# A change to a kernel

A Trainium2 kernel in raw Bass. Each change is traced through the code before it is run; then its result is given, and at the end why.

## The inputs

From the reference program:

~~~python
kernel_name = 'mk_decoder_preln_d1_seqx_r4_5abea3'
~~~

The reference program's inputs, by name, type and shape:

~~~text
x: float32 [32, 128, 512]
ctx_2048: float32 [32, 128, 512]
L0_attn_Wq: float32 [512, 512]
L0_attn_bq: float32 [512]
L0_attn_Wk: float32 [512, 512]
L0_attn_bk: float32 [512]
L0_attn_Wv: float32 [512, 512]
L0_attn_bv: float32 [512]
L0_attn_Wo: float32 [512, 512]
L0_attn_bo: float32 [512]
L0_xattn_wq: float32 [512, 512]
L0_xattn_bq: float32 [512]
L0_xattn_wkv: float32 [1024, 512]
L0_xattn_bkv: float32 [1024]
L0_xattn_wp: float32 [512, 512]
L0_xattn_bp: float32 [512]
L0_ffn_router_w: float32 [64, 512]
L0_ffn_w_gate: float32 [64, 512, 192]
L0_ffn_w_up: float32 [64, 512, 192]
L0_ffn_w_down: float32 [64, 192, 512]
~~~

## The kernel

This version passes the check below. Parts that the changes do not touch are left out, as marked.

~~~python
from contextlib import ExitStack
import numpy as np
import concourse.bass as bass
from concourse import mybir
F32 = mybir.dt.float32
F32R = mybir.dt.float32r
BF16 = mybir.dt.bfloat16
U32 = mybir.dt.uint32
ALU = mybir.AluOpType
ACT = mybir.ActivationFunctionType
AX_X = mybir.AxisListType.X
P = 128
B = 32
D = 512
KT = D // P
H = 16
DH = D // H
NG = 4
GH = H // NG
VW = DH + 1
E = 64
# ... lines 22 to 27 left out
SLOTS = E * CAP
NOWHERE = 2 * SLOTS
SCALE = float(DH) ** -0.5
LN_EPS = 1e-5
ROUND = 1.5 * 2.0 ** 23
# ... lines 33 to 39 stand in the diff
def until(eng, semaphore, value):
    if not isinstance(value, int) or value > 0:
# ... lines 42 to 48 stand in the diff
    def sb(name, shape, dt=F32):
        return st.enter_context(nc.sbuf_tensor(name, shape, dt))
    def sem(name):
        return st.enter_context(nc.semaphore(name))
    with st:
        bank = st.enter_context(nc.psum_tensor("bank", [P, 8, 512], F32))
        def bank_bf16(b):
            return bank[:, b, :].bitcast(BF16)[:, 0:D]
        idf = sb("idf", [P, P])
        idb = sb("idb", [P, P], BF16)
        mask_add = sb("mask_add", [P, P], BF16)
        before = sb("before", [P, P], BF16)
# ... lines 61 to 68 left out
        xq_wT = sb("xq_wT", [P, KT, D], BF16)
        xp_wT = sb("xp_wT", [P, KT, D], BF16)
        xq_ws = sb("xq_ws", [P, KT])
        xp_ws = sb("xp_ws", [P, KT])
# ... lines 73 to 80 stand in the diff
        ctx_sb = sb("ctx_sb", [P, D])
        xn = sb("xn", [P, D])
        xT_hi = sb("xT_hi", [P, KT, P], F32R)
        xT_lo = sb("xT_lo", [P, KT, P], F32R)
        roped = sb("roped", [P, 2 * D])
        qT = sb("qT", [P, NG, P])
        kbd = sb("kbd", [P, NG, GH, P])
        v1 = sb("v1", [P, H, VW])
# ... lines 89 to 91 left out
        att = sb("att", [P, D])
# ... lines 93 to 95 left out
        cT_hi = sb("cT_hi", [P, KT, P], F32R)
        cT_lo = sb("cT_lo", [P, KT, P], F32R)
        xk_sb = sb("xk_sb", [P, D])
        xkbd = sb("xkbd", [P, NG, GH, P])
        xv1 = sb("xv1", [P, H, VW])
        xn2 = sb("xn2", [P, D])
# ... lines 102 to 113 stand in the diff
        chosen = sb("chosen", [P, E], BF16)
        chosen_before = sb("chosen_before", [P, E], BF16)
        slots = sb("slots", [P, TOPK], U32)
        SMALL_AT = [0]
# ... lines 118 to 122 left out
        x_amax, x_s, x_rs = cols(1), cols(1), cols(1)
        o_amax, o_s, o_rs = cols(1), cols(1), cols(1)
        sums = cols(H)
        xsums = cols(H)
# ... lines 127 to 130 left out
        s_const = sem("const_loaded")
        s_wload = [sem(f"weight_loaded_{k}") for k in range(2)]
        s_bload = sem("bias_loaded")
        d_wchain = sem("dve_setup_step")
        s_x_in, s_x_res, s_ctx = sem("x_in_loaded"), sem("x_res_loaded"), sem("ctx_loaded")
        s_x2_stored, s_scatter, s_filled = sem("x2_stored"), sem("rows_scattered"), sem("routed_filled")
        s_init, s_init2 = sem("pool_constants"), sem("fill_row_ready")
        s_wsplit, s_wprep, s_wT, s_wTr = sem("weights_split"), sem("weight_steps"), sem("weight_transposed"), sem("weight_transposes_read")
        p_xT, p_qk, p_v = sem("pe_xT"), sem("pe_qk"), sem("pe_v")
# ... lines 140 to 146 stand in the diff
        p_x3T, p_log, p_pos = sem("pe_x3T"), sem("pe_logits"), sem("pe_positions")
# ... lines 148 to 154 stand in the diff
        d_ln = {k: sem(f"dve_ln_{k}") for k in ln}
        d_xT, d_rope, d_qT = sem("dve_xT"), sem("dve_rope"), sem("dve_qT")
# ... lines 157 to 173 stand in the diff
            for name in ("q", "k", "v", "xk", "xv", "o"):
                W[name] = tuple(matrices.enter_context(nc.sbuf_tensor(f"w_{name}_{part}", [P, KT, D], F32R))
                                for part in ("hi", "lo"))
# ... lines 177 to 208 left out
        def _(sp):
            sp.dma_start(x_in[:, :], x[0]).then_inc(s_x_in, 16)
            for dst, src in ((idf, ident_f), (cos_sb, cos_t), (sin_sb, sin_t), (slot_base, slot0)):
                sp.dma_start(dst[:, :], src).then_inc(s_const, 16)
            for k, src in enumerate((causal, prior)):
                sp.dma_start(att[:, k * P:(k + 1) * P], src).then_inc(s_const, 16)
            sp.dma_start(xq_bs[:, :], xbq.rearrange("(g p) -> p g", p=P),
# ... lines 216 to 221 stand in the diff
                sp.dma_start(STAGE[n % 2][:, :, :], src.rearrange("(t p) n -> p t n", p=P)).then_inc(s_wload[n % 2], 16)
# ... lines 223 to 231 stand in the diff
                sp.dma_start(bias_f[:, 0:D], src.unsqueeze(0).to_broadcast([2, D])).then_inc(s_bload, 16)
            sp.wait_ge(s_init2, 2)
            empty = row[:, :]
            for c in range(4):
                sp.dma_start(routed.rearrange("(e p) c -> p e c", p=CAP)[:, c * 16:(c + 1) * 16, :],
                             empty.unsqueeze(1).to_broadcast([P, 16, ROW])).then_inc(s_filled, 16)
            sp.dma_start(out[B], row[:, 0:D]).then_inc(s_filled, 16)
# ... lines 239 to 248 stand in the diff
                    until(sp, d_x1, at["prev"])
                    sp.dma_start(x_res[:, :], x[at["i"]]).then_inc(s_x_res, 16)
                if with_cross:
                    until(sp, d_x2, at["x2"])
                    sp.dma_start(out[at["i_cross"]], x2[:, :]).then_inc(s_x2_stored, 16)
# ... lines 254 to 258 left out
            sp.wait_ge(p_y, B)
# ... lines 260 to 262 left out
            sp.wait_ge(s_x2_stored, 16 * B)
            sp.wait_ge(s_scatter, 16 * TOPK * B)
            def load_expert(n, e, k, first):
# ... lines 266 to 268 left out
                sp.dma_start(rows[k][:, :], routed_e[e][:, 0:D + 1]).then_inc(s_rows[k], 16)
                sp.dma_start(share[k][:, :], share_of(e), allow_slow_non_contiguous=True).then_inc(s_rows[k], 16)
# ... lines 271 to 277 left out
            sp.wait_ge(s_added, 16 * E)
        @block.tensor
        def _(pe):
            def turn(b, src, done):
                for t in range(KT):
                    last = pe.transpose(bank[:, b, t * P:(t + 1) * P], src[:, t * P:(t + 1) * P], idf[:, :])
                last.then_inc(done, 1)
            def turn_bf16(b, src, done):
# ... lines 286 to 297 stand in the diff
            def project_int8(b, src, w, done):
                for t in range(KT):
                    last = pe.matmul(bank[:, b, :], src[:, t, :], w[:, t, :], start=(t == 0), stop=(t == KT - 1))
                last.then_inc(done, 1)
            def scores(b, g, q, kb, causal_mask, done):
                last = pe.matmul(bank[:, b, :], q[:, g, :], kb[:, g, :, :].rearrange("p j t -> p (j t)"),
                                 start=True, stop=not causal_mask)
                if causal_mask:
                    last = pe.matmul(bank[:, b, :], idb[:, :], mask_add[:, :].unsqueeze(1).to_broadcast([P, GH, P]),
                                     start=False, stop=True)
                last.then_inc(done, 1)
            def turn_probs(b, g, done):
                for j in range(GH):
                    last = pe.transpose(bank[:, b, j * P:(j + 1) * P], probs[:, g, j * P:(j + 1) * P], idf[:, :])
                last.then_inc(done, 1)
            def weigh(b, g, vals, done):
                for j in range(GH):
                    h = g * GH + j
                    at = (h % 8) * VW
                    last = pe.matmul(bank[:, b, at:at + VW], probsT[:, g, j * P:(j + 1) * P], vals[:, h, :],
                                     start=True, stop=True)
                last.then_inc(done, 1)
# ... lines 320 to 325 left out
            def next_xT(ordinal):
                until(pe, d_ln["self"], nth(ordinal, 7, 7))
                until(pe, a_pT, nth(ordinal - 1, 4, 3))
                turn(0, xn, p_xT)
            def body(cur, with_self, with_cross, with_before, last_x):
                prev = cur - 1
                if with_self:
                    until(pe, a_xT, cur)
                    until(pe, d_xT, cur)
                    until(pe, a_xkbd, prev)
                    project(1, xT_hi, xT_lo, "q")
                    until(pe, d_att, nth(prev, 4, 4))
# ... lines 338 to 410 stand in the diff
                        turn_probs(SELF_BANK[g], g, p_pT)
                if with_cross:
                    until(pe, a_o8T, prev)
                    project_int8(7, xo8T, xp_wT, p_xp)
                if with_self:
                    for g in range(2, 4):
                        until(pe, a_exp, nth(cur, 4, g + 1))
                        turn_probs(SELF_BANK[g], g, p_pT)
# ... lines 419 to 441 stand in the diff
                    until(pe, d_aT, cur)
                    project(4, attT_hi, attT_lo, "o").then_inc(p_y, 1)
            pe.wait_ge(s_const, 16 * N_CONST)
            pe.wait_ge(s_init, 9)
            for n, (w8, bias_row) in enumerate(((0, None), (1, None))):
                pe.wait_ge(s_wprep, 6 + n + 1)
                src = roped[:, :].bitcast(BF16).rearrange("p (g n) -> p g n", g=KT) if n == 0 else \
                    rot[:, :].bitcast(BF16).rearrange("p (g n) -> p g n", g=KT)
                for t in range(KT):
                    for g in range(KT):
                        last = pe.transpose(bank_bf16(t)[:, g * P:(g + 1) * P], src[:, g, t * P:(t + 1) * P], idb[:, :])
                last.then_inc(s_wT, 1)
                pe.wait_ge(s_wTr, n + 1)
            pe.wait_ge(s_wprep, 9)
            for g in range(KT):
# ... lines 457 to 463 stand in the diff
            body(1, True, False, False, False)
            body(2, True, True, False, False)
            with pe.Fori(3, B) as cur:
# ... lines 467 to 515 left out
        def _(act):
            def copy(dst, src, done):
                act.activation(dst, src, ACT.Copy).then_inc(done, 1)
# ... lines 519 to 523 left out
            def exponentials(b, g, done):
# ... lines 525 to 528 left out
                last.then_inc(done, 1)
            def flat(t):
                return t[:, :, :].rearrange("p t n -> p (t n)")
            def next_xT(ordinal):
                until(act, p_xT, ordinal)
                until(act, p_v, ordinal - 1)
                copy(flat(xT_hi), bank[:, 0, :], a_xT)
            def cross_exp(g, prev):
                until(act, d_xmax, nth(prev, 4, g + 1))
                until(act, p_pT, nth(prev, 4, 4))
# ... lines 539 to 578 stand in the diff
                        until(act, p_xpT, nth(prev, 4, g + 1))
                        until(act, p_pv, nth(prev, 4, 4))
                        copy(probsT[:, g, :], bank[:, CROSS_BANK[g], :], a_xpT)
                if with_self:
                    for g in range(NG):
                        if with_cross:
                            until(act, p_xpT, nth(prev, 4, g + 1))
                        until(act, d_max, nth(cur, 4, g + 1))
# ... lines 587 to 597 stand in the diff
                        if with_cross:
                            until(act, p_xpv, nth(prev, 4, 4))
                        copy(probsT[:, g, :], bank[:, SELF_BANK[g], :], a_pT)
                    if not last_x:
# ... lines 602 to 609 stand in the diff
                    copy(flat(attT_hi), bank[:, 6, :], a_aT)
                    until(act, p_xkT, cur)
                    until(act, p_xs, nth(prev, 4, 4))
                    spread_keys(1, xkbd, (0, 1))
                if with_cross:
# ... lines 615 to 617 left out
                if with_self:
                    spread_keys(1, xkbd, (2, 3)).then_inc(a_xkbd, 1)
# ... lines 620 to 653 left out
        def _(dve):
            def norm_start(kind, src, m):
                s, c = d_ln[kind], ln[kind]
                dve.bn_stats(c["stats"], src).then_inc(s, 1)
# ... lines 658 to 661 left out
                dve.tensor_scalar(c["v"], c["mv"][:, 1:2], LN_EPS, None, ALU.add).then_inc(s, 1)
            def norm_end(kind, src, dst, m):
                s, c = d_ln[kind], ln[kind]
                until(dve, g_pow[kind], m)
                dve.scalar_tensor_tensor(out=c["t"], in0=c["v"], scalar=c["r0"], in1=c["r0"], op0=ALU.mult,
                                         op1=ALU.mult).then_inc(s, 1)
                until(dve, s, nth(m, 7, 4))
                dve.tensor_scalar(c["u"], c["t"], -0.5, 1.5, ALU.mult, ALU.add).then_inc(s, 1)
                until(dve, s, nth(m, 7, 5))
# ... lines 671 to 689 stand in the diff
                                  hi[:, :, :].rearrange("p t n -> p (t n)").bitcast(F32), ALU.subtract).then_inc(done, 1)
            def group_max(b, g, ready, value, done):
# ... lines 692 to 707 stand in the diff
                dve.scalar_tensor_tensor(out=ok, in0=bank[:, 7, E:2 * E], scalar=float(CAP), in1=m01,
                                         op0=ALU.is_lt, op1=ALU.mult).then_inc(d_r2, 1)
                dve.scalar_tensor_tensor(out=at, in0=bank[:, 7, E:2 * E], scalar=-1.0, in1=slot_base[:, :],
                                         op0=ALU.mult, op1=ALU.add).then_inc(d_r2, 1)
            def route_slots(m):
                s = d_r2
                ok, at, key = (router[:, k, :] for k in (3, 4, 5))
                until(dve, s, nth(m, 6, 2))
                dve.tensor_tensor(key, ok, at, ALU.mult).then_inc(s, 1)
# ... lines 717 to 721 left out
                dve.tensor_scalar(slots[:, :], key8, -1.0, float(NOWHERE), ALU.mult, ALU.add).then_inc(s, 1)
                dve.tensor_tensor(chosen_before[:, :], chosen_before[:, :], chosen[:, :], ALU.add).then_inc(s, 1)
            def next_xT(ordinal):
                until(dve, a_xT, ordinal)
                until(dve, p_v, ordinal - 1)
                low_part(xT_lo, 0, xT_hi, d_xT)
            def rotate(cur):
# ... lines 729 to 736 left out
                dve.tensor_tensor(ro, qk, cos_sb[:, :].unsqueeze(1).to_broadcast([P, heads, DH]),
                                  ALU.mult).then_inc(d_rope, 1)
                dve.tensor_tensor(rt[:, :, 0:hd], qk[:, :, hd:DH],
                                  sin_sb[:, 0:hd].unsqueeze(1).to_broadcast([P, heads, hd]),
                                  ALU.mult).then_inc(d_rope, 1)
                dve.tensor_tensor(rt[:, :, hd:DH], qk[:, :, 0:hd],
                                  sin_sb[:, hd:DH].unsqueeze(1).to_broadcast([P, heads, hd]),
                                  ALU.mult).then_inc(d_rope, 1)
                until(dve, d_rope, nth(cur, 4, 3))
                dve.tensor_tensor(roped[:, :], roped[:, :], rot[:, :], ALU.add).then_inc(d_rope, 1)
            def body(cur, with_self, with_cross, with_before, last_x):
                prev = cur - 1
                if with_cross:
                    until(dve, p_y, prev)
                    until(dve, s_x_res, prev * 16)
                    dve.tensor_tensor(x1[:, :], bank[:, 4, :], x_res[:, :], ALU.add).then_inc(d_x1, 1)
                    until(dve, d_x1, prev)
                    norm_start("cross", x1[:, :], prev)
# ... lines 755 to 766 stand in the diff
                    rotate(cur)
                    if not last_x:
                        until(dve, s_x_in, (cur + 1) * 16)
                        norm_start("self", x_in[:, :], cur + 1)
                if with_before:
                    route_slots(prev - 1)
                if with_self and not last_x:
# ... lines 774 to 804 stand in the diff
                    dve.scalar_tensor_tensor(out=x2[:, :], in0=bank[:, 7, :], scalar=o_s, in1=xp_row[:, :],
                                             op0=ALU.mult, op1=ALU.mult).then_inc(d_x2, 1)
                    until(dve, d_x2, nth(prev, 2, 1))
                    until(dve, g_x1b, prev)
                    dve.tensor_tensor(x2[:, :], x2[:, :], x1[:, :], ALU.add).then_inc(d_x2, 1)
# ... lines 810 to 825 stand in the diff
                if with_cross:
                    route_max(prev)
                    route_choose_rest(prev)
            def self_max(g, cur, with_cross):
                if with_cross:
                    until(dve, a_xexp, nth(cur - 1, 4, g + 1))
                group_max(SELF_BANK[g], g, p_s, nth(cur, 4, g + 1), d_max)
            def route_max(m):
                until(dve, p_log, m)
                dve.tensor_reduce(l_max, bank[:, 7, 0:E], AX_X, ALU.max, negate=True).then_inc(d_r1, 1)
            def route_choose_rest(m):
# ... lines 837 to 841 left out
                dve.reciprocal(e_rs, e_sum).then_inc(s, 1)
# ... lines 843 to 847 left out
                dve.tensor_scalar(t_den, t_sum, e_rs, 1e-20, ALU.mult, ALU.add).then_inc(s, 1)
# ... lines 849 to 851 left out
                dve.reciprocal(t_rd, t_den).then_inc(s, 1)
                dve.tensor_copy(chosen[:, :], m01).then_inc(s, 1)
                until(dve, s, nth(m, 11, 9))
                dve.tensor_tensor(t_f, e_rs, t_rd, ALU.mult).then_inc(s, 1)
                until(dve, s, nth(m, 11, 10))
                dve.scalar_tensor_tensor(out=row[:, D + 1:ROW], in0=ex, scalar=t_f, in1=m01, op0=ALU.mult,
                                         op1=ALU.mult).then_inc(s, 1)
# ... lines 859 to 863 left out
            def chained(instruction):
                step[0] += 1
                instruction.then_inc(d_wchain, 1)
                dve.wait_ge(d_wchain, step[0])
            for n, (name, _) in enumerate(weights_in):
                dve.wait_ge(s_wload[n % 2], 16 * (n // 2 + 1))
                hi, lo = W[name]
# ... lines 871 to 880 stand in the diff
                dve.wait_ge(s_bload, 16 * (n + 1))
                chained(dve.tensor_copy(hi_b, bias_f[:, 0:D]))
                chained(dve.tensor_tensor(lo_b, bias_f[:, 0:D], x1[0:2, :], ALU.subtract))
                chained(dve.tensor_scalar(lo_b, lo_b, pick[:, 1:2], None, ALU.mult))
                dve.scalar_tensor_tensor(out=bias2[name][:, :], in0=x1[0:2, :], scalar=pick[:, 0:1], in1=lo_b,
                                         op0=ALU.mult, op1=ALU.add).then_inc(s_wprep, 1)
                dve.wait_ge(s_wprep, n + 1)
            for n, (src, dst, ws) in enumerate(((STAGE[2], roped, xq_ws), (STAGE[3], rot, xp_ws))):
# ... lines 889 to 897 left out
                dve.tensor_scalar(whole, src[:, :, :], ROUND, None, ALU.subtract).then_inc(s_wprep, 1)
# ... lines 899 to 904 left out
            dve.memset(kbd[:, :, :, :], 0.0).then_inc(d_wchain, 1)
            dve.memset(xkbd[:, :, :, :], 0.0).then_inc(d_wchain, 1)
# ... lines 907 to 920 left out
            def multiply(n, k):
                until(dve, m_silu, n)
                until(dve, m_hT, n - 2)
                dve.tensor_tensor(hidden[k % 2], bank[:, 2 + k % 2, F:2 * F], gated[k % 2],
                                  ALU.mult).then_inc(m_h, 1)
            def scale_output(n, k, use):
# ... lines 927 to 930 left out
                dve.tensor_scalar(scaled_y[k % 2][:, :], bank[:, 6 + k % 2, :], share[k], None,
                                  ALU.mult).then_inc(m_y, 1)
# ... lines 933 to 953 left out
        def _(pool):
# ... lines 955 to 958 left out
            def scatter(m):
# ... lines 960 to 962 left out
                for k in range(TOPK):
                    pool.indirect_dma_start(routed, bass.IndirectOffsetOnAxis(ap=slots[:, k:k + 1], axis=0),
                                            row[:, :], None, bounds_check=SLOTS - 1,
                                            oob_is_err=False).then_inc(s_scatter, 16)
            def number_tokens(m):
                until(pool, s_scatter, nth(m - 1, 16 * TOPK, 16 * TOPK))
                apart(pool)
# ... lines 970 to 977 stand in the diff
                    rsqrt("self", cur + 1)
                if with_before:
                    scatter(prev - 1)
                if with_cross:
# ... lines 982 to 986 left out
            pool.memset(v1[:, :, DH:VW], 1.0).then_inc(s_init, 1)
            pool.memset(xv1[:, :, DH:VW], 1.0).then_inc(s_init, 1)
            pool.memset(row[:, :], 0.0).then_inc(s_init2, 1)
# ... lines 990 to 995 left out
            pool.wait_ge(s_const, 16 * N_CONST)
            for dst, src in ((idb, idf[:, :]), (mask_add, att[:, 0:P]), (before, att[:, P:2 * P])):
                pool.tensor_copy(dst[:, :], src).then_inc(s_init, 1)
# ... lines 999 to 1011 left out
            def add_output(n, k):
# ... lines 1013 to 1015 left out
                pool.indirect_dma_start(out.rearrange("b p d -> (b p) d"),
                                        bass.IndirectOffsetOnAxis(ap=token_of[k % 2], axis=0),
                                        scaled_y[k % 2][:, :], None, bounds_check=TOKENS + P - 1,
                                        oob_is_err=True, compute_op=ALU.add).then_inc(s_added, 16)
# ... lines 1020 to 1024 left out
            pool.wait_ge(s_added, 16 * E)
def tables():
# ... lines 1027 to 1030 left out
    return {
# ... lines 1032 to 1036 left out
        "slot0": np.tile(np.float32(NOWHERE) - CAP * np.arange(E, dtype=np.float32), (P, 1)).astype(np.float32),
    }
def kernel(**inputs):
    from concourse import bacc
    from concourse.bass_utils import run_bass_kernel_spmd
# ... lines 1042 to 1048 stand in the diff
        "xbq": a["L0_xattn_bq"], "xbk": bkv[:D], "xbv": bkv[D:], "xbp": a["L0_xattn_bp"],
        "routerT": a["L0_ffn_router_w"].T, "w_gate": a["L0_ffn_w_gate"], "w_up": a["L0_ffn_w_up"],
        "w_down": a["L0_ffn_w_down"], **tables(),
    }
# ... lines 1053 to 1057 left out
    layer(nc, out=out, **args)
    result = run_bass_kernel_spmd(nc, [{f"in_{k}": v for k, v in arrays.items()}], core_ids=[0])
    return result.results[0]["out"][:B]
~~~

## The check

Each version is built for the chip and then run in the instruction-level simulator with its race detector on. The run must end, and the outputs must be finite and agree with the reference within bounds. A version can fail by a data race, a semaphore race, a deadlock, NaN or inf, wrong values, a read of memory that it has not written, or a refusal by the build. The simulator fills memory that was never written with NaN and refuses most reads of bytes that still belong to an earlier tile.

## Change 1, to the kernel above

~~~diff
--- before.py
+++ after.py
@@ -33,7 +33,7 @@
 QMAX = 127.0
 MASKED = -1e30
 RING = 8
-CROSS_BANK = (0, 4, 5, 1)
+CROSS_BANK = (0, 4, 3, 1)
 SELF_BANK = (2, 6, 0, 4)
 def nth(ordinal, per, j):
     return (ordinal - 1) * per + j
@@ -42,7 +42,7 @@
         eng.wait_ge(semaphore, value)
 def apart(eng):
     eng.nop(nofuse=True)
-def layer(nc, x, ctx_in, qT_w, kT_w, vT_w, oT_w, xkT_w, xvT_w, xq_w, xp_w, bq, bk, bv, bo, xbq, xbk, xbv,
+def layer(nc, x, ctxT_in, qT_w, kT_w, vT_w, oT_w, xkT_w, xvT_w, xq_w, xp_w, bq, bk, bv, bo, xbq, xbk, xbv,
           xbp, routerT, w_gate, w_up, w_down, cos_t, sin_t, ident_f, causal, prior, slot0, out):
     routed = nc.dram_tensor("routed", (SLOTS, ROW), F32).ap()
     st = ExitStack()
@@ -73,8 +73,7 @@
         xq_bs = sb("xq_bs", [P, KT])
         xp_row = sb("xp_row", [P, D])
         xp_bias = sb("xp_bias", [P, D])
-        r_hi = sb("r_hi", [P, KT, E], F32R)
-        r_lo = sb("r_lo", [P, KT, E], F32R)
+        router_w = sb("router_w", [P, KT, E])
         rstep = sb("rstep", [P, 8])
         x_in = sb("x_in", [P, D])
         x_res = sb("x_res", [P, D])
@@ -102,12 +101,12 @@
         xq8 = sb("xq8", [P, D], BF16)
         xq8T = sb("xq8T", [P, KT, P], BF16)
         cq = xk_sb
-        cqT = qT
         xatt = sb("xatt", [P, D])
         xo8, xo8T = xq8, xq8T
         x2 = sb("x2", [P, D])
+        cqT = x2[:, :].rearrange("p (g t) -> p g t", g=NG)
         row = sb("row", [P, ROW])
-        x3T_hi, x3T_lo = cT_hi, cT_lo
+        x3T = xn2[:, :]
         small = sb("small", [P, 128])
         half = sb("half", [P, 1])
         router = sb("router", [P, 8, E])
@@ -140,7 +139,7 @@
         p_qkT = sem("pe_qkT")
         p_s, p_pT, p_pv = sem("pe_scores"), sem("pe_probsT"), sem("pe_pv")
         p_aT, p_y = sem("pe_attT"), sem("pe_y")
-        p_cT, p_xk, p_xv, p_xkT = sem("pe_ctxT"), sem("pe_xk"), sem("pe_xv"), sem("pe_xkT")
+        p_xk, p_xv, p_xkT = sem("pe_xk"), sem("pe_xv"), sem("pe_xkT")
         p_q8T, p_cq, p_cqT = sem("pe_xq8T"), sem("pe_cq"), sem("pe_cqT")
         p_xs, p_xpT, p_xpv = sem("pe_xscores"), sem("pe_xprobsT"), sem("pe_xpv")
         p_o8T, p_xp = sem("pe_xo8T"), sem("pe_xp")
@@ -148,7 +147,7 @@
         a_xT, a_v, a_kbd = sem("act_xT"), sem("act_v"), sem("act_kbd")
         a_exp, a_pT = sem("act_exp"), sem("act_probsT")
         a_aT = sem("act_attT")
-        a_cT, a_xk, a_xv, a_xkbd = sem("act_ctxT"), sem("act_xk"), sem("act_xv"), sem("act_xkbd")
+        a_xk, a_xv, a_xkbd = sem("act_xk"), sem("act_xv"), sem("act_xkbd")
         a_q8T, a_cq, a_cqT = sem("act_xq8T"), sem("act_cq"), sem("act_cqT")
         a_xexp, a_xpT, a_o8T = sem("act_xexp"), sem("act_xprobsT"), sem("act_xo8T")
         a_x3T, a_rexp = sem("act_x3T"), sem("act_router_exp")
@@ -157,17 +156,18 @@
         d_kbd = sem("dve_kbd")
         d_max, d_att = sem("dve_max"), sem("dve_att")
         d_aT, d_x1 = sem("dve_attT"), sem("dve_x1")
-        d_cT = sem("dve_ctxT")
+        d_cqT = sem("dve_cqT")
         d_q8, d_xmax = sem("dve_quant_x"), sem("dve_xmax")
         d_xatt, d_o8, d_x2 = sem("dve_xatt"), sem("dve_quant_o"), sem("dve_x2")
-        d_x3T, d_r1, d_r2 = sem("dve_x3T"), sem("dve_route"), sem("dve_slots")
+        d_r1, d_r2 = sem("dve_route"), sem("dve_slots")
         g_pow = {k: sem(f"pool_rsqrt_{k}") for k in ln}
+        g_cT = sem("pool_ctxT")
         g_x1b, g_tok = sem("pool_x1_bias"), sem("pool_token_number")
         weights_in = (("q", qT_w), ("k", kT_w), ("v", vT_w), ("xk", xkT_w), ("xv", xvT_w), ("o", oT_w))
         STAGE = {0: probs, 1: probsT, 2: kbd[:, :, :, :].rearrange("p g j t -> p g (j t)"),
                  3: xkbd[:, :, :, :].rearrange("p g j t -> p g (j t)")}
         bias_in = (("q", bq), ("k", bk), ("v", bv), ("xk", xbk), ("xv", xbv), ("o", bo))
-        N_CONST = 8 + 3
+        N_CONST = 8 + 4
         bias_f = roped[0:2, :]
         W = {}
         with ExitStack() as matrices:
@@ -216,6 +216,7 @@
                          allow_slow_non_contiguous=True).then_inc(s_const, 16)
             sp.dma_start(xp_bias[:, :], xbp.unsqueeze(0).to_broadcast([P, D])).then_inc(s_const, 16)
             sp.dma_start(pick[:, :], ident_f[0:2, 0:2]).then_inc(s_const, 16)
+            sp.dma_start(router_w[:, :, :], routerT.rearrange("(t p) e -> p t e", p=P)).then_inc(s_const, 16)
             for n, (name, src) in enumerate(weights_in):
                 if n >= 2:
                     sp.wait_ge(s_wsplit, n - 1)
@@ -223,9 +224,6 @@
                 if n == 0:
                     sp.dma_start(STAGE[2][:, :, :], xq_w.rearrange("(g p) n -> p g n", p=P)).then_inc(s_const, 16)
                     sp.dma_start(STAGE[3][:, :, :], xp_w.rearrange("(g p) n -> p g n", p=P)).then_inc(s_const, 16)
-            sp.wait_ge(s_wsplit, len(weights_in) - 1)
-            sp.dma_start(STAGE[0][:, 0, 0:KT * E].rearrange("p (t e) -> p t e", t=KT),
-                         routerT.rearrange("(t p) e -> p t e", p=P)).then_inc(s_wload[0], 16)
             for n, (name, src) in enumerate(bias_in):
                 if n >= 1:
                     sp.wait_ge(s_wprep, n)
@@ -239,10 +237,10 @@
             def body(cur, with_self, with_cross, last_x):
                 prev = cur - 1
                 at = {k: (v if isinstance(v, int) else sp.snap(v)) for k, v in dict(
-                    prev=prev, normed=nth(cur, 7, 7), x2=nth(prev, 2, 2), i=prev, i_cross=cur - 2, i_next=cur).items()}
-                if with_self:
-                    until(sp, p_cT, at["prev"])
-                    sp.dma_start(ctx_sb[:, :], ctx_in[at["i"]]).then_inc(s_ctx, 16)
+                    prev=prev, normed=nth(cur, 7, 7), x2=nth(prev, 2, 2), split=nth(prev, 2, 2), i=prev, i_cross=cur - 2, i_next=cur).items()}
+                if with_self:
+                    until(sp, g_cT, at["split"])
+                    sp.dma_start(ctx_sb[:, :].rearrange("p (t n) -> p t n", t=KT), ctxT_in[at["i"]].rearrange("(t p) n -> p t n", p=P)).then_inc(s_ctx, 16)
                     if not last_x:
                         until(sp, d_ln["self"], at["normed"])
                         sp.dma_start(x_in[:, :], x[at["i_next"]]).then_inc(s_x_in, 16)
@@ -286,12 +284,14 @@
                 for t in range(KT):
                     last = pe.transpose(bank_bf16(b)[:, t * P:(t + 1) * P], src[:, t * P:(t + 1) * P], idb[:, :])
                 last.then_inc(done, 1)
-            def project(b, hi, lo, name):
+            def project(b, hi, lo, name, halfway=None):
                 w_hi, w_lo = W[name]
                 pe.matmul(bank[:, b, :], ones2[:, :], bias2[name][:, :], start=True, stop=False)
                 for t in range(KT):
                     pe.matmul(bank[:, b, :], hi[:, t, :], w_hi[:, t, :], start=False, stop=False)
                     pe.matmul(bank[:, b, :], hi[:, t, :], w_lo[:, t, :], start=False, stop=False)
+                    if t == 1 and halfway:
+                        halfway()
                 for t in range(KT):
                     last = pe.matmul(bank[:, b, :], lo[:, t, :], w_hi[:, t, :], start=False, stop=(t == KT - 1))
                 return last
@@ -338,73 +338,63 @@
                     project(2, xT_hi, xT_lo, "k").then_inc(p_qk, 1)
                 if with_before:
                     positions(prev - 1)
-                if with_self:
-                    until(pe, s_ctx, cur * 16)
-                    turn(5, ctx_sb, p_cT)
-                if with_cross:
+                def quantised_x():
                     until(pe, d_q8, nth(prev, 6, 6))
-                    until(pe, a_x3T, prev - 1)
-                    until(pe, d_x3T, prev - 1)
                     turn_bf16(3, xq8, p_q8T)
+                if with_self:
+                    until(pe, a_aT, prev)
+                    until(pe, d_aT, prev)
+                    project(6, xT_hi, xT_lo, "v", quantised_x if with_cross else None).then_inc(p_v, 1)
+                else:
+                    quantised_x()
+                if with_cross:
                     until(pe, a_q8T, prev)
                     until(pe, d_x1, prev)
                     project_int8(4, xq8T, xq_wT, p_cq)
                 if with_self:
-                    until(pe, a_aT, prev)
-                    until(pe, d_aT, prev)
-                    project(6, xT_hi, xT_lo, "v").then_inc(p_v, 1)
+                    until(pe, g_cT, nth(cur, 2, 2))
+                    until(pe, a_x3T, prev - 1)
+                    project(5, cT_hi, cT_lo, "xk").then_inc(p_xk, 1)
                 if with_cross:
                     until(pe, a_cq, prev)
                     if with_before:
                         until(pe, d_r2, nth(prev - 1, 6, 2))
                     turn(7, cq, p_cqT)
                 if with_self:
-                    until(pe, a_cT, cur)
-                    until(pe, d_cT, cur)
-                    if with_cross:
-                        until(pe, a_q8T, prev)
-                    project(3, cT_hi, cT_lo, "xk").then_inc(p_xk, 1)
-                if with_cross:
-                    until(pe, a_cqT, prev)
-                    until(pe, a_xkbd, prev)
-                    scores(0, 0, cqT, xkbd, False, p_xs)
-                    scores(4, 1, cqT, xkbd, False, p_xs)
-                    scores(5, 2, cqT, xkbd, False, p_xs)
-                    if with_self:
-                        until(pe, d_rope, nth(cur, 4, 3))
-                    scores(1, 3, cqT, xkbd, False, p_xs)
-                if with_self:
                     until(pe, d_rope, nth(cur, 4, 4))
                     turn(2, roped[:, 0:D], p_qkT)
                     until(pe, a_v, cur)
                     turn(6, roped[:, D:2 * D], p_qkT)
                 if with_cross:
-                    for g in range(3):
-                        until(pe, a_xexp, nth(prev, 4, g + 1))
-                        turn_probs(CROSS_BANK[g], g, p_xpT)
+                    until(pe, a_cqT, prev)
+                    until(pe, d_cqT, prev)
+                    until(pe, a_xkbd, prev)
+                    for g in range(NG):
+                        scores(CROSS_BANK[g], g, cqT, xkbd, False, p_xs)
                 if with_self:
                     until(pe, d_qT, cur)
                     until(pe, a_kbd, cur)
                     until(pe, d_kbd, cur)
-                    scores(2, 0, qT, kbd, True, p_s)
-                if with_cross:
-                    until(pe, a_xexp, nth(prev, 4, 4))
-                    turn_probs(CROSS_BANK[3], 3, p_xpT)
-                if with_self:
-                    scores(6, 1, qT, kbd, True, p_s)
+                for g in range(NG):
+                    if with_cross:
+                        until(pe, a_xexp, nth(prev, 4, g + 1))
+                        turn_probs(CROSS_BANK[g], g, p_xpT)
+                    if with_self and g < 2:
+                        scores(SELF_BANK[g], g, qT, kbd, True, p_s)
+                if with_self:
                     until(pe, a_xk, cur)
                 if with_cross:
                     for g in range(NG):
                         until(pe, a_xpT, nth(prev, 4, g + 1))
-                        weigh(3 if g < 2 else 7, g, xv1, p_xpv)
+                        weigh(5 if g < 2 else 7, g, xv1, p_xpv)
                 if with_self:
                     scores(0, 2, qT, kbd, True, p_s)
                     scores(4, 3, qT, kbd, True, p_s)
-                    project(5, cT_hi, cT_lo, "xv").then_inc(p_xv, 1)
+                    project(3, cT_hi, cT_lo, "xv").then_inc(p_xv, 1)
                     turn(1, xk_sb, p_xkT)
                 if with_cross:
                     until(pe, d_o8, nth(prev, 6, 6))
-                    turn_bf16(3, xo8, p_o8T)
+                    turn_bf16(5, xo8, p_o8T)
                 if with_self:
                     for g in range(2):
                         until(pe, a_exp, nth(cur, 4, g + 1))
@@ -419,23 +409,20 @@
                     until(pe, a_xv, cur)
                     for g in range(NG):
                         until(pe, a_pT, nth(cur, 4, g + 1))
-                        weigh(5 if g < 2 else 2, g, v1, p_pv)
+                        weigh(3 if g < 2 else 2, g, v1, p_pv)
                     if not last_x:
                         next_xT(cur + 1)
                 if with_cross:
                     until(pe, d_ln["ffn"], nth(prev, 7, 7))
-                    turn(3, row[:, 0:D], p_x3T)
+                    turn(5, row[:, 0:D], p_x3T)
                 if with_self:
                     until(pe, d_att, nth(cur, 4, 4))
                     turn(6, att, p_aT)
                 if with_cross:
                     until(pe, a_x3T, prev)
-                    until(pe, d_x3T, prev)
                     for t in range(KT):
-                        pe.matmul(bank[:, 7, 0:E], x3T_hi[:, t, :], r_hi[:, t, :], start=(t == 0), stop=False)
-                        pe.matmul(bank[:, 7, 0:E], x3T_hi[:, t, :], r_lo[:, t, :], start=False, stop=False)
-                        last = pe.matmul(bank[:, 7, 0:E], x3T_lo[:, t, :], r_hi[:, t, :], start=False,
-                                         stop=(t == KT - 1))
+                        last = pe.matmul(bank[:, 7, 0:E], x3T[:, t * P:(t + 1) * P], router_w[:, t, :],
+                                         start=(t == 0), stop=(t == KT - 1))
                     last.then_inc(p_log, 1)
                 if with_self:
                     until(pe, a_aT, cur)
@@ -457,7 +444,7 @@
                 last = pe.matmul(bank[:, 5, g * P:(g + 1) * P], ones_f[:, :], xn2[:, g * P:(g + 1) * P],
                                  start=True, stop=True)
             last.then_inc(s_wT, 1)
-            pe.wait_ge(s_wsplit, 7)
+            pe.wait_ge(s_wsplit, len(weights_in))
             pe.wait_ge(s_wprep, 10)
             pe.wait_ge(s_wTr, 3)
             next_xT(1)
@@ -539,40 +526,34 @@
                 exponentials(CROSS_BANK[g], g, a_xexp)
             def body(cur, with_self, with_cross, last_x):
                 prev = cur - 1
-                if with_self:
-                    until(act, p_cT, cur)
-                    until(act, p_xv, prev)
-                    until(act, p_log, prev - 1)
-                    copy(flat(cT_hi), bank[:, 5, :], a_cT)
                 if with_cross:
                     until(act, p_q8T, prev)
                     until(act, p_xp, prev - 1)
                     copy(flat(xq8T), bank_bf16(3), a_q8T)
+                if with_self:
+                    until(act, p_v, cur)
+                    until(act, p_pv, nth(prev, 4, 4))
+                    copy(v1[:, :, 0:DH], bank[:, 6, :].rearrange("p (h d) -> p h d", h=H), a_v)
+                if with_cross:
                     until(act, p_cq, prev)
                     until(act, p_xkT, prev)
                     act.activation(cq[:, :], bank[:, 4, :], ACT.Copy, scale=x_s).then_inc(a_cq, 1)
-                if with_self:
-                    until(act, p_v, cur)
-                    until(act, p_pv, nth(prev, 4, 4))
-                    copy(v1[:, :, 0:DH], bank[:, 6, :].rearrange("p (h d) -> p h d", h=H), a_v)
-                if with_cross:
                     until(act, p_cqT, prev)
-                    until(act, p_s, nth(prev, 4, 4))
-                    for g in range(NG):
+                    until(act, s_x2_stored, (prev - 1) * 16)
+                    for g in (0, 1):
                         last = act.activation(cqT[:, g, :], bank[:, 7, g * P:(g + 1) * P], ACT.Identity,
                                               scale=xq_ws[:, g:g + 1], bias=xq_bs[:, g:g + 1])
                     last.then_inc(a_cqT, 1)
                 if with_self:
                     until(act, p_xk, cur)
                     until(act, p_xkT, prev)
-                    copy(xk_sb[:, :], bank[:, 3, :], a_xk)
-                if with_cross:
-                    for g in range(3):
-                        cross_exp(g, prev)
-                if with_self:
+                    copy(xk_sb[:, :], bank[:, 5, :], a_xk)
                     until(act, p_qkT, nth(cur, 2, 2))
                     until(act, p_s, nth(prev, 4, 4))
                     spread_keys(6, kbd, (0, 1)).then_inc(a_kbd, 1)
+                if with_cross:
+                    for g in range(3):
+                        cross_exp(g, prev)
                 if with_cross:
                     cross_exp(3, prev)
                     for g in range(NG):
@@ -587,11 +568,11 @@
                         exponentials(SELF_BANK[g], g, a_exp)
                     until(act, p_xv, cur)
                     until(act, p_xpv, nth(prev, 4, 4))
-                    copy(xv1[:, :, 0:DH], bank[:, 5, :].rearrange("p (h d) -> p h d", h=H), a_xv)
+                    copy(xv1[:, :, 0:DH], bank[:, 3, :].rearrange("p (h d) -> p h d", h=H), a_xv)
                 if with_cross:
                     until(act, p_o8T, prev)
                     until(act, p_cq, prev)
-                    copy(flat(xo8T), bank_bf16(3), a_o8T)
+                    copy(flat(xo8T), bank_bf16(5), a_o8T)
                 if with_self:
                     for g in range(NG):
                         until(act, p_pT, nth(cur, 4, g + 1))
@@ -602,8 +583,7 @@
                         next_xT(cur + 1)
                 if with_cross:
                     until(act, p_x3T, prev)
-                    until(act, p_xv, cur if with_self else prev)
-                    copy(flat(x3T_hi), bank[:, 3, :], a_x3T)
+                    copy(x3T, bank[:, 5, :], a_x3T)
                 if with_self:
                     until(act, p_aT, cur)
                     until(act, p_y, prev)
@@ -671,19 +651,19 @@
                 dve.tensor_tensor(c["r"], c["u"], c["r0"], ALU.mult).then_inc(s, 1)
                 until(dve, s, nth(m, 7, 6))
                 dve.tensor_scalar(dst, src, c["mv"][:, 0:1], c["r"], ALU.subtract, ALU.mult).then_inc(s, 1)
-            def quantise(src, tmp, dst, amax, scale, rscale, s, m, dst_free=None, dst_value=0):
+            def find_scale(src, amax, scale, rscale, s, m):
                 dve.tensor_reduce(amax, src, AX_X, ALU.max, apply_absolute_value=True).then_inc(s, 1)
                 until(dve, s, nth(m, 6, 1))
                 dve.tensor_scalar(scale, amax, 1.0 / QMAX, 1e-8, ALU.mult, ALU.max).then_inc(s, 1)
                 until(dve, s, nth(m, 6, 2))
                 dve.reciprocal(rscale, scale).then_inc(s, 1)
+            def quantise(src, tmp, dst, rscale, s, m, free, free_value):
                 until(dve, s, nth(m, 6, 3))
                 dve.tensor_scalar(tmp, src, rscale, ROUND, ALU.mult, ALU.add).then_inc(s, 1)
                 until(dve, s, nth(m, 6, 4))
                 dve.tensor_scalar(tmp, tmp, ROUND + QMAX, ROUND - QMAX, ALU.min, ALU.max).then_inc(s, 1)
                 until(dve, s, nth(m, 6, 5))
-                if dst_free is not None:
-                    until(dve, dst_free, dst_value)
+                until(dve, free, free_value)
                 dve.tensor_scalar(dst, tmp, ROUND, None, ALU.subtract).then_inc(s, 1)
             def low_part(dst, b, hi, done):
                 dve.tensor_tensor(dst[:, :, :].rearrange("p t n -> p (t n)"), bank[:, b, :],
@@ -692,16 +672,15 @@
                 until(dve, ready, value)
                 dve.tensor_reduce(negmax[:, g * GH:(g + 1) * GH], bank[:, b, :].rearrange("p (j k) -> p j k", j=GH),
                                   AX_X, ALU.max, negate=True).then_inc(done, 1)
-            def average(banks, dst, total, done, m, ready):
-                for half_ in range(2):
-                    until(dve, ready, nth(m, 4, 2 + 2 * half_))
-                    o = bank[:, banks[half_], 0:8 * VW].rearrange("p (h d) -> p h d", h=8)
-                    t = total[:, 8 * half_:8 * half_ + 8]
-                    dve.reciprocal(t, o[:, :, DH]).then_inc(done, 1)
-                    until(dve, done, nth(m, 4, 2 * half_ + 1))
-                    dve.tensor_tensor(dst[:, 256 * half_:256 * half_ + 256].rearrange("p (h d) -> p h d", h=8),
-                                      o[:, :, 0:DH], t.unsqueeze(2).to_broadcast([P, 8, DH]),
-                                      ALU.mult).then_inc(done, 1)
+            def average(half_, b, dst, total, done, m, ready):
+                until(dve, ready, nth(m, 4, 2 + 2 * half_))
+                o = bank[:, b, 0:8 * VW].rearrange("p (h d) -> p h d", h=8)
+                t = total[:, 8 * half_:8 * half_ + 8]
+                dve.reciprocal(t, o[:, :, DH]).then_inc(done, 1)
+                until(dve, done, nth(m, 4, 2 * half_ + 1))
+                dve.tensor_tensor(dst[:, 256 * half_:256 * half_ + 256].rearrange("p (h d) -> p h d", h=8),
+                                  o[:, :, 0:DH], t.unsqueeze(2).to_broadcast([P, 8, DH]),
+                                  ALU.mult).then_inc(done, 1)
             def slot_candidates(m):
                 m01, ok, at = (router[:, k, :] for k in (2, 3, 4))
                 until(dve, p_pos, m)
@@ -755,12 +734,8 @@
                     norm_end("cross", x1[:, :], xn2[:, :], prev)
                     until(dve, d_ln["cross"], nth(prev, 7, 7))
                     until(dve, a_cq, prev - 1)
-                    quantise(xn2[:, :], xatt[:, :], xq8[:, :], x_amax, x_s, x_rs, d_q8, prev, p_o8T, prev - 1)
-                if with_self:
-                    until(dve, a_cT, cur)
-                    until(dve, p_xv, prev)
-                    until(dve, p_log, prev - 1)
-                    low_part(cT_lo, 5, cT_hi, d_cT)
+                    find_scale(xn2[:, :], x_amax, x_s, x_rs, d_q8, prev)
+                    quantise(xn2[:, :], xatt[:, :], xq8[:, :], x_rs, d_q8, prev, p_o8T, prev - 1)
                 if with_before:
                     slot_candidates(prev - 1)
                 if with_self:
@@ -774,31 +749,43 @@
                     until(dve, p_xT, cur)
                     norm_end("self", x_in[:, :], xn[:, :], cur + 1)
                 if with_cross:
-                    until(dve, a_exp, nth(prev, 4, 4))
-                    for g in range(NG):
-                        group_max(CROSS_BANK[g], g, p_xs, nth(prev, 4, g + 1), d_xmax)
+                    until(dve, p_cqT, prev)
+                    until(dve, s_x2_stored, (prev - 1) * 16)
+                    for g in (2, 3):
+                        last = dve.tensor_scalar(cqT[:, g, :], bank[:, 7, g * P:(g + 1) * P], xq_ws[:, g:g + 1],
+                                                 xq_bs[:, g:g + 1], ALU.mult, ALU.add)
+                    last.then_inc(d_cqT, 1)
                 if with_self:
                     until(dve, p_qkT, nth(cur, 2, 1))
                     until(dve, p_s, nth(prev, 4, 4))
-                    if with_cross:
-                        until(dve, p_xs, nth(prev, 4, 4))
                     dve.tensor_scalar(qT[:, :, :].rearrange("p g t -> p (g t)"), bank[:, 2, :], SCALE, None,
                                       ALU.mult).then_inc(d_qT, 1)
+                if with_cross:
+                    until(dve, a_exp, nth(prev, 4, 4))
+                    for g in (0, 1):
+                        group_max(CROSS_BANK[g], g, p_xs, nth(prev, 4, g + 1), d_xmax)
+                if with_self:
                     until(dve, p_qkT, nth(cur, 2, 2))
                     for j in (2, 3):
                         last = dve.tensor_copy(kbd[j * DH:(j + 1) * DH, :, j, :],
                                                bank[j * DH:(j + 1) * DH, 6, :].rearrange("p (g t) -> p g t", g=NG))
                     last.then_inc(d_kbd, 1)
+                if with_cross:
+                    for g in (2, 3):
+                        group_max(CROSS_BANK[g], g, p_xs, nth(prev, 4, g + 1), d_xmax)
+                if with_self:
                     for g in range(2):
                         self_max(g, cur, with_cross)
                 if with_cross:
-                    average((3, 7), xatt, xsums, d_xatt, prev, p_xpv)
+                    average(0, 5, xatt, xsums, d_xatt, prev, p_xpv)
+                    average(1, 7, xatt, xsums, d_xatt, prev, p_xpv)
+                    until(dve, d_xatt, nth(prev, 4, 4))
+                    find_scale(xatt[:, :], o_amax, o_s, o_rs, d_o8, prev)
                 if with_self:
                     for g in range(2, NG):
                         self_max(g, cur, with_cross)
                 if with_cross:
-                    until(dve, d_xatt, nth(prev, 4, 4))
-                    quantise(xatt[:, :], xn2[:, :], xo8[:, :], o_amax, o_s, o_rs, d_o8, prev, p_q8T, prev)
+                    quantise(xatt[:, :], xn2[:, :], xo8[:, :], o_rs, d_o8, prev, p_q8T, prev)
                     until(dve, p_xp, prev)
                     until(dve, s_x2_stored, (prev - 1) * 16)
                     until(dve, d_o8, nth(prev, 6, 6))
@@ -810,16 +797,14 @@
                     until(dve, d_x2, nth(prev, 2, 2))
                     norm_start("ffn", x2[:, :], prev)
                 if with_self:
-                    average((5, 2), att, sums, d_att, cur, p_pv)
+                    average(0, 3, att, sums, d_att, cur, p_pv)
                 if with_cross:
                     until(dve, s_scatter, nth(prev - 1, 16 * TOPK, 16 * TOPK))
                     norm_end("ffn", x2[:, :], row[:, 0:D], prev)
-                if with_self and not last_x:
-                    next_xT(cur + 1)
-                if with_cross:
-                    until(dve, a_x3T, prev)
-                    low_part(x3T_lo, 3, x3T_hi, d_x3T)
-                if with_self:
+                if with_self:
+                    average(1, 2, att, sums, d_att, cur, p_pv)
+                    if not last_x:
+                        next_xT(cur + 1)
                     until(dve, a_aT, cur)
                     until(dve, p_y, prev)
                     low_part(attT_lo, 6, attT_hi, d_aT)
@@ -871,10 +856,6 @@
                 chained(dve.tensor_copy(hi[:, :, :], STAGE[n % 2][:, :, :]))
                 dve.tensor_tensor(lo[:, :, :], STAGE[n % 2][:, :, :], hi[:, :, :].bitcast(F32),
                                   ALU.subtract).then_inc(s_wsplit, 1)
-            dve.wait_ge(s_wload[0], 16 * 4)
-            staged = STAGE[0][:, 0, 0:KT * E].rearrange("p (t e) -> p t e", t=KT)
-            chained(dve.tensor_copy(r_hi[:, :, :], staged))
-            dve.tensor_tensor(r_lo[:, :, :], staged, r_hi[:, :, :].bitcast(F32), ALU.subtract).then_inc(s_wsplit, 1)
             dve.wait_ge(s_const, 16 * N_CONST)
             hi_b, lo_b = x1[0:2, :].bitcast(F32R), x2[0:2, :]
             for n, (name, _) in enumerate(bias_in):
@@ -970,8 +951,18 @@
                 pool.tensor_scalar(row[:, D:D + 1], row[:, D:D + 1], float(P), None, ALU.add).then_inc(g_tok, 1)
             def body(cur, with_self, with_cross, with_before, last_x):
                 prev = cur - 1
+                if with_self:
+                    until(pool, s_ctx, cur * 16)
+                    until(pool, p_xv, prev)
+                    pool.tensor_copy(cT_hi[:, :, :].rearrange("p t n -> p (t n)"), ctx_sb[:, :]).then_inc(g_cT, 1)
                 if with_cross:
                     rsqrt("cross", prev)
+                if with_self:
+                    until(pool, g_cT, nth(cur, 2, 1))
+                    pool.tensor_tensor(cT_lo[:, :, :].rearrange("p t n -> p (t n)"), ctx_sb[:, :],
+                                       cT_hi[:, :, :].rearrange("p t n -> p (t n)").bitcast(F32),
+                                       ALU.subtract).then_inc(g_cT, 1)
+                if with_cross:
                     until(pool, d_ln["cross"], nth(prev, 7, 7))
                     pool.tensor_tensor(x1[:, :], x1[:, :], xp_bias[:, :], ALU.add).then_inc(g_x1b, 1)
                 if with_self and not last_x:
@@ -1042,7 +1033,7 @@
     a = {k: np.asarray(v) for k, v in inputs.items()}
     wkv, bkv = a["L0_xattn_wkv"], a["L0_xattn_bkv"]
     arrays = {
-        "x": a["x"], "ctx_in": a["ctx_2048"],
+        "x": a["x"], "ctxT_in": a["ctx_2048"].transpose(0, 2, 1),
         "qT_w": a["L0_attn_Wq"].T, "kT_w": a["L0_attn_Wk"].T, "vT_w": a["L0_attn_Wv"].T, "oT_w": a["L0_attn_Wo"].T,
         "xkT_w": wkv[:D].T, "xvT_w": wkv[D:].T, "xq_w": a["L0_xattn_wq"], "xp_w": a["L0_xattn_wp"],
         "bq": a["L0_attn_bq"], "bk": a["L0_attn_bk"], "bv": a["L0_attn_bv"], "bo": a["L0_attn_bo"],
~~~

### Trace

**Step 1. Hunks.**
- `CROSS_BANK` becomes (0, 4, 3, 1).
- `ctx_in` becomes `ctxT_in`. The host transposes it.
- `r_hi`/`r_lo` become F32 `router_w`, and its load joins `s_const` (`N_CONST` 12).
- `cqT` becomes a view of `x2`. `x3T` becomes `xn2`.
- `p_cT`, `a_cT`, `d_cT` and `d_x3T` go. `d_cqT` and `g_cT` arrive.
- SP: the context load waits on `g_cT`.
- PE: `quantised_x` runs halfway through the "v" projection. xk moves to bank 5, xv to bank 3, cross PV to banks 5/7, xo8T and x3T to bank 5, self PV to banks 3/2. The router is one fp32 matmul chain.
- ACT: a new order, and `cqT` groups 0 and 1 only.
- DVE: `find_scale` split off, `average` per half, `cqT` groups 2 and 3.
- DVE setup: the router split is dropped.
- Pool: makes `cT_hi` and `cT_lo`.

**Step 2. Setup counts.** Printed `s_const` increments are 4 tables, 2 masks, `xq_bs`, `xp_bias`, `pick`, `router_w` and two stages. That is 12, matching `8 + 4`. The router's `s_wload[0]` load left together with its wait `16 * 4`. Its seventh `s_wsplit` left too, and PE now waits `len(weights_in)` = 6. SBUF shrinks by 1 KiB per partition: 2048 bytes leave and 1024 arrive.

**Step 3. Context path.** Does Pool read `ctx_sb` before the load, or SP overwrite it too early?
- At cur=1 the SP wait is 0. Pool waits `s_ctx` 16, then makes `g_cT` 1 and 2.
- At cur=2 SP waits 2, so both Pool reads are done. At cur=10 it waits 18, and at cur=32 it waits 62.
- `cT_lo` waits `nth(cur, 2, 1)`, which covers the Pool-to-Pool dependency.
- Overwriting the old `cT` is held by `until(pool, p_xv, prev)`, the last projection that reads it.
- PE reads after `until(pe, g_cT, nth(cur, 2, 2))`.

The layout "(t p) n -> p t n" puts features on partitions, as `cT_hi[:, t, :]` needs. All Pool operands are in SBUF.

**Step 4. `cqT` inside `x2`.** Is the previous x2 still wanted when ACT writes?
- The store is covered by `until(act, s_x2_stored, (prev - 1) * 16)`: 0 at cur=2, 16 at cur=3, 496 at cur=33. DVE has the same wait.
- DVE's `norm_end("ffn", x2…)` for prev-1 precedes `p_x3T`, on which ACT waited in the body before.
- The new x2 comes after `p_xp`, behind the PE scores that read `cqT`.

The SBUF alias is ordered.

**Step 5. `x3T` inside `xn2`.** ACT writes after `p_x3T`, which follows `d_ln["ffn"]` and hence `quantise(xatt, xn2…)`. The next cross norm overwrites `xn2` after `p_y` of prev, and PE issues that behind `p_log` of prev-1. PE matmuls complete in program order, so this is held.

**Step 6. Bank 3.**
- q8T is written after `d_att` of prev, on which PE waited before the "k" projection.
- ACT reads it, and PE waits `a_q8T` before the cross scores reach bank 3.
- Scores are read by max and exp, then turned after `a_xexp`. The turned copy leaves before `a_xpT`, and xv follows all four `a_xpT`.
- Self PV waits `a_xv`.

The halfway transposes write bank 3 while the open "v" group is in bank 6, so its accumulation bits stay.

**Step 7. Bank 5.** xk waits `a_x3T` of prev-1. Cross PV waits `a_xk`. xo8T waits `d_o8` 6, after `average(0, 5, …)`. x3T follows `until(pe, a_o8T, prev)`. These are ordered.

**Step 8. Banks 0, 1, 4.** Cross group 3 in bank 1 follows `d_rope` 4. Bank 4 follows `a_cq`. Bank 0 follows `a_xT` and `d_xT`.

**Step 9. Bank 7 at `cqT`.** Two engines now drain one bank.
- ACT: `until(act, p_cqT, prev)`, then `bank[:, 7, g * P:(g + 1) * P]` for g in (0, 1), columns 0 to 255, partitions 0 to 127.
- DVE: `until(dve, p_cqT, prev)`, then the same bank for g in (2, 3), columns 256 to 511, partitions 0 to 127.

Does anything order the two? Both wait on the same PE increment and the same store count. `a_cqT` is waited on by PE only, and `d_cqT` likewise. Between `p_cqT` and its read ACT has no wait on DVE, and DVE has none on ACT. DVE's preceding `rotate` and `norm_end("self", …)` delay it in time but put no edge towards ACT's reads.

The Trainium skill's PSUM page says that two engines touching one bank and one 32-partition quadrant together raise `PSUM_COLLISION`. It includes a ScalarE read against a VectorE read, and disjoint columns. All four quadrants are shared here.

The other shared drain, bank 6 into `kbd`, differs. DVE takes `bank[j * DH:(j + 1) * DH, 6, :]` for j in (2, 3), and `spread_keys(6, kbd, (0, 1))` has the other blocks, so the quadrants are disjoint. `low_part` waits for ACT's copy before reading the same bank. At cur=2 (prev=1), at every loop trip and in the final cross-only body, the bank 7 pair stands unordered. This is a bank conflict.

**Step 10. Deadlock.**
- PE stops mid-"v" for `d_q8`. DVE needs `p_y` of prev, Pool's rsqrt and `p_o8T` of prev-1, none from PE's later work. Pool's context wait needs SP's load, which is held only by prior-body events.
- ACT takes `p_v` before `p_cq`, and PE issues them in that order.
- PE waits `d_rope` 4 and issues both `p_qkT` before it needs `a_cqT`. ACT's `a_kbd` and DVE's `qT` come after their own `cqT` work.
- DVE's self maxima 0 and 1 precede `average`, and PE's `scores` for them precede `weigh`. Maxima 2 and 3 precede `quantise`, on which `d_o8` depends.

No cycle shows.

**Step 11. Values and operands.** DVE's `xq_ws` mult and `xq_bs` add match ACT's scale and bias, and both pointers are F32. The router in plain fp32 loses nothing against the split. The counts of `d_q8` and `d_o8` remain 6 each.

**Step 12. Weighing.** SBUF reuse, counts and waits close. The one open place is step 9: unordered ACT and DVE reads of bank 7 in all quadrants, first met in body 2. They hold different columns and neither writes, so a detector that ignores read pairs would let it go. By the hardware rule it is a bank conflict, and the forecast is a failure as a data race of that kind.

Verdict before the run: it fails with a data race (chance of passing: 42 in 100).

### Result

The version failed with a data race.

~~~text
PsumBankConflict: PSUM bank conflict (core 0): Activation READ(bank) and the earlier DVE READ(bank) both use PSUM bank 7, partitions 0-31, and nothing orders them: the earlier instruction is DVE instruction #122 and engine Activation is only synchronized with DVE instructions through #109.
Prior Instruction I-2816 : DVE TensorScalarPtr out=[dt.float32@x2_set+384:[[512, 128], [1, 128]]] in=[dt.float32@bank_set+3968:[[4096, 128], [1, 128]], dt.float32@xq_ws_set+3:[[4, 128], [1, 1]], dt.float32@xq_bs_set+3:[[4, 128], [1, 1]]] op0=AluOpType.mult reverse0=False op1=AluOpType.add reverse1=False apply_transpose=False is_tensor_scalar_addr=False is_scalar_tensor_tensor=False is_tensor_tensor_scan=False negate_second_output=False  update:S[dve_cqT]++1
Current Instruction I-2018 : ACT Activation wait:S[pe_cqT]>=1 out=[dt.float32@x2_set:[[512, 128], [1, 128]]] in=[dt.float32@bank_set+3584:[[4096, 128], [1, 128]], dt.float32@xq_bs_set:[[4, 128], [1, 1]], dt.float32@xq_ws_set:[[4, 128], [1, 1]], 0] func=ActivationFunctionType.Identity 
~~~

## Trying a fix

Step 9 found this fault. The message pairs its bank 7 reads: DVE I-2816, column 384 (g = 3), updating `d_cqT`, and Activation I-2018, column 0 (g = 0), waiting `p_cqT` 1. DVE #122 exceeds the synchronized #109. Waiting on `a_cqT` orders DVE's reads after ACT's.

~~~diff
--- before.py
+++ after.py
@@ -750,5 +750,5 @@
                     norm_end("self", x_in[:, :], xn[:, :], cur + 1)
                 if with_cross:
-                    until(dve, p_cqT, prev)
+                    until(dve, a_cqT, prev)
                     until(dve, s_x2_stored, (prev - 1) * 16)
                     for g in (2, 3):
~~~

`a_cqT` follows ACT's two reads and, through ACT's own wait, `p_cqT`. It counts one per body, so `prev` is right at 2, in the loop and at 33. Before it ACT needs `p_v`, `p_cq` and `p_cqT`, none of which needs later DVE work, so no cycle closes. PE still waits `d_cqT` before bank 7 is written again. The remaining risk is a second fault in the large reordering, although the other printed bank handovers appear ordered. Chance of passing: 85 in 100.

The patched version passed the check.

The pass confirms that `until(dve, a_cqT, prev)` clears the conflict and closes no cycle; the patched version was not run on a chip. The patch cures the fault, since ordering the two bank 7 reads is what the rule asks for. It gives up their overlap, while the split of the four groups stays. A wait on `d_cqT` in ACT, before its two reads, would be another place to set the order; it was not tried.

## Why change 1 failed

The deciding rule is from the Trainium skill's PSUM page: two engines may not use one bank and 32-partition quadrant at once, reads and disjoint columns included. In the version before the change ACT alone drained all four groups, so no second reader needed ordering.

A chip would likely be harmed too, wherever the two reads overlap: the page measured ScalarE read against VectorE read as a collision with mostly wrong data. Not run on a chip here.

The trace in hindsight. The forecast before the run was right, and step 9 decided it. The recounts hold: 12 `s_const` increments; `g_cT` waits of 0, 2, 18 and 62; store waits of 0, 16 and 496; 6 increments each for `d_q8` and `d_o8`.

Step 9's contrast with bank 6 rests partly on `spread_keys`, whose body is left out. Step 12 left open whether a detector might "let it go" for two reads; the message settles that it does not. The patched version passed, so no second fault stood behind this one in the check.

To carry over. When a change splits one PSUM drain between ScalarE and VectorE, check that the two reads lie in different banks or 32-partition quadrants or are ordered by a semaphore; disjoint columns and a shared wait on the producer do not suffice.
